# A change to a kernel

A Trainium2 kernel in raw Bass. Each change is traced through the code before it is run; then its result is given, and at the end why.

## The inputs

The reference program's inputs, by name, type and shape:

~~~text
L0_attn_x: float32 [4, 1024, 256]
L0_attn_W0: float32 [256, 256]
L0_attn_A_init: float32 [256, 8]
L0_attn_B_init: float32 [8, 256]
L0_attn_log_lr: float32 [256]
L0_attn_Wq: float32 [256, 256]
L0_attn_Wk: float32 [256, 256]
L0_attn_Wv: float32 [256, 256]
L0_attn_Wo: float32 [256, 256]
L0_attn_Wg: float32 [256, 256]
L0_attn_ln_g: float32 [256]
L0_attn_ln_b: float32 [256]
L0_attn_ls_g: float32 [256]
L0_ffn_gate_w: float32 [16, 256]
L0_ffn_Wg: float32 [16, 512, 256]
L0_ffn_Wu: float32 [16, 512, 256]
L0_ffn_Wd: float32 [16, 256, 512]
L0_ffn_Ws_g: float32 [512, 256]
L0_ffn_Ws_u: float32 [512, 256]
L0_ffn_Ws_d: float32 [256, 512]
L1_attn_gamma: float32 [256]
L1_attn_beta: float32 [256]
L1_attn_Wq: float32 [256, 1024]
L1_attn_Wkv: float32 [256, 2048]
L1_attn_Wo: float32 [1024, 256]
L1_ffn_Wr: float32 [8, 256]
L1_ffn_br: float32 [8]
L1_ffn_Wl1: float32 [8, 256, 1024]
L1_ffn_bl1: float32 [8, 1024]
L1_ffn_Wl2: float32 [8, 512, 256]
L1_ffn_bl2: float32 [8, 256]
L1_ffn_biases_N: float32 [8]
~~~

## The kernel

This version passes the check below. Parts that the changes do not touch are left out, as marked.

~~~python
from contextlib import ExitStack
import numpy as np
import concourse.bass as bass
from concourse import mybir
F32 = mybir.dt.float32
F32R = mybir.dt.float32r
I32 = mybir.dt.int32
U32 = mybir.dt.uint32
ALU = mybir.AluOpType
ACT = mybir.ActivationFunctionType
AX = mybir.AxisListType.X
ds = bass.ds
P = 128
B, T, C = 4, 1024, 256
N = B * T
NT = N // P
KC = C // P
CH = 512
# ... lines 19 to 28 left out
TB = T // P
QKV = 3 * 2 * DH
SCALE = DH ** -0.5
E1, H1, TOP = 8, 512, 2
KH = H1 // P
SLOT_TILES = N * TOP // P + E1
SLOTS = SLOT_TILES * P
class Steps:
    def __init__(self, eng, sem, per_turn=None):
        self.eng, self.sem, self.per_turn = eng, sem, per_turn
# ... lines 39 to 44 left out
    def done(self, ins):
        ins.then_inc(self.sem, 1)
        self.k += 1
    def wait(self):
        at = self.base + self.k
        self.eng.wait_ge(self.sem, at if self.turn is None else self.turn * self.per_turn + at)
class Scope:
    def __init__(self, nc, name, ctx):
        self.nc, self.name, self.ctx, self.held = nc, name, ctx, []
        ctx.callback(self.release)
    def sb(self, name, cols, dt=F32, rows=P):
        return self.ctx.enter_context(self.nc.sbuf_tensor(f"{self.name}_{name}", [rows, cols], dt))
    def banks(self):
        ps = self.ctx.enter_context(self.nc.psum_tensor(f"{self.name}_ps", [P, 8 * CH], F32))
        self.all_banks = ps[:, :]
        return [ps[:, i * CH:(i + 1) * CH] for i in range(8)]
    def sem(self, name):
        self.held.append(self.nc.alloc_semaphore(f"{self.name}_{name}"))
        return self.held[-1]
    def release(self):
        if self.held:
            self.nc.clear_and_free_semaphores(self.held)
            self.nc.all_engine_barrier()
    def sems(self, name, n=2):
        return [self.sem(f"{name}{i}") for i in range(n)]
# ... lines 70 to 73 left out
class Norm:
    def __init__(self, s, name):
        self.stats = s.sb(name + "_stats", NT * 6)
        self.mean, self.var, self.rstd, self.t, self.u, self.std = (s.sb(f"{name}_{x}", NT) for x in ("mean", "var", "rstd", "t", "u", "std"))
        self.var_ready, self.std_ready = s.sem(name + "_var_ready"), s.sem(name + "_std_ready")
# ... lines 79 to 106 left out
def normalize(nc, name, d, first):
    with ExitStack() as ctx:
        s = Scope(nc, name, ctx)
        n_exp = E0 if first else E1
        x = s.sb("x", NT * C)
        stage = [s.sb(f"stage{u}", TC * C) for u in range(2)]
        ident = s.sb("ident", P)
# ... lines 114 to 116 left out
        logT = s.sb("logT", N, rows=n_exp)
# ... lines 118 to 124 left out
        consts = s.sem("consts")
        x_in = s.sems("x_in", 8)
        dve_steps = s.sem("dve_steps")
        x_added = s.sem("x_added")
        loaded, squashed, gated = s.sems("loaded"), s.sems("squashed"), s.sems("gated")
# ... lines 130 to 132 left out
        stored = s.sems("stored")
        log_ps, log_sb = s.sems("log_ps"), s.sems("log_sb")
        x_stored = s.sem("x_stored")
        logs_stored = s.sem("logs_stored")
        H = NCH // 2
        with nc.Block() as block:
            @block.sync
            def _(sp):
                sp.dma_start(ident[:, :], d.ident).then_inc(consts, 16)
                sp.dma_start(gate_w[:, :], d.gate_w[name]).then_inc(consts, 16)
                sp.dma_start(gain[:, :], d.gain[name]).then_inc(consts, 16)
                sp.dma_start(off[:, :], d.off[name]).then_inc(consts, 16)
                for g in range(NCH):
                    sp.dma_start(tiles(x[:, g * TC * C:(g + 1) * TC * C]), rows_of(d.x, g)).then_inc(x_in[g], 16)
                if not first:
                    with sp.Fori(0, H) as i:
                        for u in range(2):
                            sp.wait_ge(gated[u], i)
                            sp.dma_start(tiles(sg[u][:, :]), rows_of(d.s, i * 2 + u)).then_inc(loaded[u], 16)
                            sp.dma_start(tiles(zg[u][:, :]), rows_of(d.z, i * 2 + u)).then_inc(loaded[u], 16)
                    sp.wait_ge(x_added, NCH)
                    sp.dma_start(d.x2.rearrange("(t p) c -> p t c", p=P), tiles(x[:, :], NT)).then_inc(x_stored, 16)
                with sp.Fori(0, H) as i:
                    for u in range(2):
                        sp.wait_ge(stage_ready[u], i + 1)
                        sp.dma_start(rows_of(d.xn[name], i * 2 + u), tiles(stage[u][:, :])).then_inc(stored[u], 16)
                if not first:
                    with sp.Fori(0, H) as i:
                        for u in range(2):
                            sp.wait_ge(turned_sb[u], KC * H + KC * (i + 1))
                            for c in range(KC):
                                sp.dma_start(d.hT1[c * P:(c + 1) * P, ds(i * T + u * CH, CH)],
                                             turned[u][:, c * CH:(c + 1) * CH]).then_inc(stored[u], 16)
# ... lines 166 to 169 left out
                for u in range(2):
                    sp.wait_ge(stored[u], 16 * H * (1 if first else 1 + KC))
# ... lines 172 to 174 left out
            def _(dve):
# ... lines 176 to 203 left out
                with dve.Fori(0, H) as i:
                    st.loop(i, 2 * 2 * TC)
                    for u in range(2):
                        dve.wait_ge(turned_ps[u], KC * i)
                        dve.wait_ge(stored[u], 16 * i)
# ... lines 209 to 228 left out
                with dve.Fori(0, H) as i:
                    st.loop(i, 2 * TC)
                    for u in range(2):
                        dve.wait_ge(turned_ps[u], KC * H + KC * i)
                        dve.wait_ge(stored[u], 16 * H)
# ... lines 234 to 241 left out
            def _(pe):
                pe.wait_ge(consts, 64)
                def turn(i, u, sweep):
                    pe.wait_ge(stage_ready[u], i + 1 + sweep * H)
                    for c in range(KC):
                        pe.wait_ge(turned_sb[u], KC * (i + sweep * H))
                        for t in range(TC):
                            last = pe.transpose(ps[2 * u + c][:, t * P:(t + 1) * P],
                                                stage[u][:, t * C + c * P:t * C + (c + 1) * P], ident[:, :])
                        last.then_inc(turned_ps[u], 1)
                with pe.Fori(0, H) as i:
                    for u in range(2):
                        turn(i, u, 0)
                        pe.wait_ge(turned_sb[u], KC * (i + 1))
                        pe.wait_ge(log_sb[u], i)
                        for c in range(KC):
                            src = turned[u][:, c * CH:(c + 1) * CH]
                            last = pe.matmul(ps[4 + u][0:n_exp, :], gate_w[:, c * n_exp:(c + 1) * n_exp], src,
                                             start=c == 0, stop=c == KC - 1)
                        last.then_inc(log_ps[u], 1)
                with pe.Fori(0, H) as i:
                    for u in range(2):
                        turn(i, u, 1)
            @block.scalar
            def _(act):
                if not first:
                    with act.Fori(0, H) as i:
                        for u in range(2):
                            act.wait_ge(loaded[u], 32 * (i + 1))
# ... lines 271 to 284 left out
                act.wait_ge(consts, 64)
                with act.Fori(0, H) as i:
                    for u in range(2):
                        if not first:
                            act.wait_ge(stored[u], 16 * H + 16 * KC * i)
                        for c in range(KC):
                            act.wait_ge(turned_ps[u], KC * H + KC * i + c + 1)
                            dst = d.hT[:, ds(i * (2 * CH) + c * N + u * CH, CH)] if first else turned[u][:, c * CH:(c + 1) * CH]
                            act.activation(dst, ps[2 * u + c], ACT.Identity, scale=gain[:, c:c + 1], bias=off[:, c:c + 1]).then_inc(turned_sb[u], 1)
def bcast(ap, n):
    return ap.unsqueeze(2).to_broadcast([ap.shape[0], ap.shape[1], n])
def first_layer(nc, d):
    with ExitStack() as ctx:
        s = Scope(nc, "l0", ctx)
# ... lines 299 to 302 left out
        a_t, b_t = s.sb("a_t", C, rows=RANK), s.sb("b_t", C, rows=RANK)
# ... lines 304 to 306 left out
        ident = s.sb("ident", P)
        row0 = s.sb("row0", 1, rows=B * E0)
        logT = s.sb("logT", N, rows=E0)
        probs, top1 = s.sb("probs", NT * E0), s.sb("top1", NT)
        work = s.sb("work", T, rows=B * E0)
        best, best_at = s.sb("best", 8, rows=B * E0), s.sb("best_at", 8, U32, rows=B * E0)
        picks_w, picks_at = s.sb("picks_w", CAP, rows=B * E0), s.sb("picks_at", CAP, rows=B * E0)
# ... lines 314 to 321 left out
        consts, router_in = s.sem("consts"), s.sem("router_in")
        prep, prep_ps = s.sem("prep"), s.sem("prep_ps")
        lr_exp = s.sem("lr_exp")
        rt_ps, rt_dve, rt_act, rows_ps, rows_sb = (s.sem(x) for x in ("rt_ps", "rt_dve", "rt_act", "rows_ps", "rows_sb"))
        picked, picks_ps = s.sem("picked"), s.sem("picks_ps")
        k_ps, v_ps, y_ps, q_ps, g_ps, o_ps, ffn_ps, dn_ps = (s.sem(x) for x in ("k_ps", "v_ps", "y_ps", "q_ps", "g_ps", "o_ps", "ffn_ps", "dn_ps"))
        k_done, y_done, th_done, gel_done, dn_done = (s.sem(x) for x in ("k_done", "y_done", "th_done", "gel_done", "dn_done"))
        v_read, q_read, o_done, hid_done, s_done = (s.sem(x) for x in ("v_read", "q_read", "o_done", "hid_done", "s_done"))
        dve_steps = s.sem("dve_steps")
# ... lines 331 to 334 left out
        with nc.Block() as block:
            @block.sync
            def _(sp):
                sp.dma_start(logT[:, :], d.logT["n0"]).then_inc(router_in, 16)
                sp.dma_start(ident[:, :], d.ident).then_inc(router_in, 16)
                for dst, src in ((a_t, d.w["A"]), (b_t, d.w["B"]), (w0, d.w["W0"]), (wo, d.w["Wo"]), (ls, d.w["ls"]),
                                 (lr_at, d.w["lr"]), (wk, d.w["Wk"]), (wv, d.w["Wv"]), (sg, d.w["Ws_g"]), (su, d.w["Ws_u"]),
                                 (sd, d.w["Ws_d"]), (wq, d.w["Wq"]), (wg, d.w["Wg"]), (pos, d.pos), (row0, d.row0)):
                    sp.dma_start(dst[:, :], src).then_inc(consts, 16)
                with sp.Fori(0, HB) as i:
                    for u in range(2):
                        sp.wait_ge(s_out[u], 16 * i)
                        sp.dma_start(tiles(xr[u][:, :]), rows_of(d.xn["n0"], i * 2 + u)).then_inc(xr_in[u], 16)
                    for u in range(2):
                        sp.wait_ge(z_made[u], i + 1)
                        sp.dma_start(rows_of(d.z, i * 2 + u), tiles(z_st[u][:, :])).then_inc(z_out[u], 16)
                        sp.wait_ge(s_made[u], i + 1)
                        sp.dma_start(rows_of(d.s, i * 2 + u), tiles(xr[u][:, :])).then_inc(s_out[u], 16)
                for u in range(2):
                    sp.wait_ge(z_out[u], 16 * HB)
                    sp.wait_ge(s_out[u], 16 * HB)
            @block.tensor
            def _(pe):
                pe.wait_ge(router_in, 32)
                for t in range(NT):
                    b, j = t // TB, t % TB
                    at = (j * B + b) * E0
                    last = pe.transpose(ps[4][:, at:at + E0], logT[:, t * P:(t + 1) * P], ident[0:E0, 0:E0])
                last.then_inc(rt_ps, 1)
                pe.wait_ge(consts, 16 * N_CONST)
# ... lines 365 to 368 left out
                for j in range(TB):
                    bank = 6 + j // 4
                    last = pe.transpose(ps[bank][0:B * E0, (j % 4) * P:(j % 4 + 1) * P], probs[:, j * B * E0:(j + 1) * B * E0], ident[:, :])
# ... lines 372 to 431 left out
                pe.transpose(ps[4][:, 0:B * E0], picks_at[:, :], ident[0:B * E0, 0:B * E0])
                pe.transpose(ps[4][:, B * E0:2 * B * E0], picks_w[:, :], ident[0:B * E0, 0:B * E0]).then_inc(picks_ps, 1)
            @block.scalar
            def _(act):
                act.wait_ge(rt_act, 1)
                act.activation(probs[:, :], probs[:, :], ACT.Exp).then_inc(rt_act, 1)
                act.wait_ge(consts, 16 * N_CONST)
# ... lines 439 to 468 left out
            def _(dve):
# ... lines 470 to 563 left out
def experts(nc, d):
    with ExitStack() as ctx:
        s = Scope(nc, "ex", ctx)
        wg, wu, wd = ([s.sb(f"{n}{u}", w) for u in range(2)] for n, w in (("wg", KC * F0), ("wu", KC * F0), ("wd", KF * C)))
        ident = s.sb("ident", P)
        rows = [s.sb(f"rows{u}", B, I32) for u in range(2)]
# ... lines 570 to 575 left out
        consts, picked, go = s.sem("consts"), s.sem("picked"), s.sem("go")
        w_in, gathered, scattered = s.sems("w_in"), s.sems("gathered"), s.sems("scattered")
        t_ps, xt_done, ffn_ps, gel_done, hid_done, dn_ps, eo_done = (s.sem(x) for x in ("t_ps", "xt_done", "ffn_ps", "gel_done", "hid_done", "dn_ps", "eo_done"))
        HE = E0 // 2
        with nc.Block() as block:
            @block.sync
            def _(sp):
                sp.dma_start(ident[:, :], d.ident).then_inc(consts, 16)
                def load(e, u):
                    sp.dma_start(wg[u][:, :], d.w["eg"][ds(e * P, P), :]).then_inc(w_in[u], 16)
                    sp.dma_start(wu[u][:, :], d.w["eu"][ds(e * P, P), :]).then_inc(w_in[u], 16)
                    sp.dma_start(wd[u][:, :], d.w["ed"][ds(e * P, P), :]).then_inc(w_in[u], 16)
                for u in range(2):
                    load(u, u)
                with sp.Fori(0, HE - 1) as i:
                    for u in range(2):
                        e = i * 2 + u
                        sp.wait_ge(dn_ps, 2 * e + 2)
                        load(e + 2, u)
            @block.gpsimd
            def _(pool):
                by_expert = d.slot_row[:, :].rearrange("p (b e) -> p b e", b=B)
                def gather(i, u):
                    pool.wait_ge(scattered[u], 16 * B * i)
                    pool.tensor_copy(rows[u][:, :].unsqueeze(2), by_expert[:, :, ds(i * 2 + u, 1)]).then_inc(picked, 1)
# ... lines 601 to 603 left out
                    for b in range(B):
                        pool.indirect_dma_start(out=xg[u][:, b * C:(b + 1) * C], out_offset=None, in_=d.xn["n0"],
                                                in_offset=bass.IndirectOffsetOnAxis(ap=rows[u][:, b:b + 1], axis=0)).then_inc(gathered[u], 16)
                def scatter(i, u):
# ... lines 608 to 610 left out
                    for b in range(B):
                        pool.indirect_dma_start(out=d.z, out_offset=bass.IndirectOffsetOnAxis(ap=rows[u][:, b:b + 1], axis=0),
# ... lines 613 to 626 left out
            def _(pe):
                def turn(i, u):
# ... lines 629 to 631 left out
                    for c in range(KC):
                        for b in range(B):
                            last = pe.transpose(ps[c][:, b * P:(b + 1) * P], xg[u][:, b * C + c * P:b * C + (c + 1) * P], ident[:, :])
# ... lines 635 to 654 left out
                pe.wait_ge(consts, 16)
# ... lines 656 to 662 left out
            def _(act):
                def turned(e, u):
                    for c in range(KC):
                        act.wait_ge(t_ps, KC * e + c + 1)
                        act.activation(xT[u][c][:, :], ps[c], ACT.Copy).then_inc(xt_done, 1)
                def gelus(e):
                    for f in range(KF):
                        act.wait_ge(ffn_ps, KF * e + f + 1)
                        act.activation(gel[f % 2][:, :], ps[2 + 2 * (f % 2)], ACT.Gelu).then_inc(gel_done, 1)
                turned(0, 0)
                with act.Fori(0, HE - 1) as i:
                    for u in range(2):
                        gelus(i * 2 + u)
                        turned(i * 2 + u + 1, 1 - u)
                gelus(E0 - 2)
                turned(E0 - 1, 1)
                gelus(E0 - 1)
            @block.vector
            def _(dve):
                with dve.Fori(0, HE) as i:
                    for u in range(2):
                        e = i * 2 + u
                        for f in range(KF):
                            dve.wait_ge(gel_done, KF * e + f + 1)
                            dve.tensor_tensor(out=hid[f][:, :], in0=gel[f % 2][:, :], in1=ps[3 + 2 * (f % 2)], op=ALU.mult).then_inc(hid_done, 1)
                        dve.wait_ge(scattered[u], 16 * B * i)
                        for b in range(B):
                            if b % 2 == 0:
                                dve.wait_ge(dn_ps, 2 * e + b // 2 + 1)
                            dve.tensor_scalar(eo[u][:, b * C:(b + 1) * C], ps[6 + b // 2][:, (b % 2) * C:(b % 2 + 1) * C],
                                              d.slot_w[:, ds(b * E0 + e, 1)], None, ALU.mult).then_inc(eo_done, 1)
UNITS = 2 * TB
LAG = 4
QW = 2 * P
BF16 = mybir.dt.bfloat16
def pair_plan(now, follow):
# ... lines 699 to 701 left out
    def turned_operands(count):
        nonlocal x
        for _ in range(count if follow else 0):
            add("X", x)
            x += 1
    if now:
        for n in range(LAG, UNITS + LAG):
# ... lines 709 to 713 left out
            if follow and n - LAG < TB:
# ... lines 715 to 722 left out
    else:
        for n in range(TB):
# ... lines 725 to 735 left out
def attention(nc, d):
    with ExitStack() as ctx:
        s = Scope(nc, "at", ctx)
# ... lines 739 to 741 left out
        cos, sin = s.sb("cos", TB * 2 * DH), s.sb("sin", TB * 4 * DH)
        ident = s.sb("ident", P)
# ... lines 744 to 746 left out
        parts = s.sb("parts", TB * 12 * DH)
        qT = [[s.sb(f"qT{u}{e}", T, F32R) for e in range(2)] for u in range(2)]
        kT = [[[s.sb(f"kT{u}{e}{o}", T, F32R) for o in range(2)] for e in range(2)] for u in range(2)]
        v = [s.sb(f"v{u}", TB * 2 * DH) for u in range(2)]
# ... lines 751 to 754 left out
        y, y_stage = s.sb("y", TB * C), s.sb("y_stage", TB * C)
# ... lines 756 to 758 left out
            at = n % 2 * 2 * CH
            return s.all_banks[:, at:at + (n // 2 + 1) * P]
        consts, bf_done = s.sem("consts"), s.sem("bf_done")
        h_in, y_out = s.sem("h_in"), s.sem("y_out")
        w_in = s.sems("w_in")
        qkv_ps, qkv_read, rot_done, hi_done, lo_done = (s.sem(x) for x in ("qkv_ps", "qkv_read", "rot_done", "hi_done", "lo_done"))
        s_ps, max_done, exp_done, inv_done, norm_done = (s.sem(x) for x in ("s_ps", "max_done", "exp_done", "inv_done", "norm_done"))
# ... lines 766 to 771 stand in the diff
        def run(eng, act_on, end=lambda b: None):
            act_on(FIRST_PLAN[0], -1, -1, 1)
            with eng.Fori(0, B - 1) as b:
                with eng.Fori(0, PAIRS // 2) as i:
                    for u in range(2):
                        act_on(BOTH[0], b * PAIRS + (i * 2 + u), i * 2 + u, u)
                end(b)
            it = (B - 1) * PAIRS
# ... lines 780 to 791 left out
        with nc.Block() as block:
            @block.sync
            def _(sp):
                for dst, src in ((ident, d.ident), (mask, d.mask), (wo, d.w["wo1"]), (cos, d.cos), (sin, d.sin)):
                    sp.dma_start(dst[:, :], src).then_inc(consts, 16)
                def open_sequence(b):
                    for c in range(KC):
                        sp.dma_start(h[:, c * T:(c + 1) * T], d.hT1[c * P:(c + 1) * P, ds(b * T, T)]).then_inc(h_in, 16)
                    sp.wait_ge(h_in, (b + 1) * (16 * KC))
                    for u in range(2):
                        sp.dma_start(w[u][:, :], d.w["qkv"][u * P:(u + 1) * P, :]).then_inc(w_in[u], 16)
                def other_weights(b):
                    with sp.Fori(0, PAIRS // 2 - 1) as i:
                        for u in range(2):
                            sp.wait_ge(qkv_ps, (b * PAIRS + (i * 2 + u + 1)) * TB)
                            sp.dma_start(w[u][:, :], d.w["qkv"][ds(i * (2 * P) + (2 + u) * P, P), :]).then_inc(w_in[u], 16)
                def store(b):
# ... lines 809 to 814 stand in the diff
                    open_sequence(b + 1)
# ... lines 816 to 821 stand in the diff
                pe.wait_ge(consts, 16 * 5)
                pe.wait_ge(bf_done, 2)
                def act_on(plan, it, pr, u):
                    r, nx = ring_uses(plan, it), it + 1
                    last_x = max([us[0] for k_, n_, us in plan if k_ == "X"], default=0) + 1
                    for kind, n, uses in plan:
                        if kind == "A":
                            if n == 0:
                                pe.wait_ge(w_in[1 - u], (it + u) * 8 + 16)
                            pe.wait_ge(qkv_read, nx * TB + n)
# ... lines 832 to 835 left out
                        elif kind == "X":
                            m, half = n % 6, n // 6
                            pe.wait_ge(lo_done, nx * TB + 4 * (half + 1))
                            bank = uses[0] % 2
                            pe.wait_ge(read[bank], r + uses[0] // 2)
                            for t in range(4):
                                src = part(4 * half + t, m if m < 2 else 2 + (m - 2) // 2, int(m in (3, 5)))
                                last = pe.transpose(ring[bank][:, t * P:(t + 1) * P], src, ident[:, :])
# ... lines 844 to 862 left out
                        elif kind == "T":
                            pe.wait_ge(norm_done, it * UNITS + n + 1)
                            for j, use in enumerate(uses):
                                bank = use % 2
                                pe.wait_ge(read[bank], r + use // 2)
                                for k in range(4 * j, min(4 * j + 4, n // 2 + 1)):
                                    last = pe.transpose(ring[bank][:, (k - 4 * j) * P:(k - 4 * j + 1) * P],
                                                        p[n % LAG][:, k * P:(k + 1) * P], ident[:, :])
# ... lines 871 to 893 left out
            def _(act):
                act.wait_ge(consts, 16 * 5)
                act.activation(ident_b[:, :], ident[:, :], ACT.Copy).then_inc(bf_done, 1)
                act.activation(mask_b[:, :], mask[:, :], ACT.Copy).then_inc(bf_done, 1)
                def act_on(plan, it, pr, u):
# ... lines 899 to 904 left out
                    for kind, n, uses in plan:
# ... lines 906 to 909 left out
                        elif kind == "T":
                            quarter, q = n // 4, n // 2 % 2
                            for j, use in enumerate(uses):
# ... lines 913 to 915 left out
                                dst = pT[quarter][n % 2][:, k0 * QW:k1 * QW].rearrange("p (k c) -> p k c", c=QW)[:, :, q * P:(q + 1) * P]
                                act.activation(dst, ring[bank][:, 0:(k1 - k0) * P].rearrange("p (k c) -> p k c", c=P), ACT.Copy).then_inc(read[bank], 1)
# ... lines 918 to 920 left out
                        elif kind == "X":
# ... lines 922 to 924 left out
                            dst = qT[1 - u][m] if m < 2 else kT[1 - u][(m - 2) // 2][m % 2]
                            act.activation(dst[:, half * CH:(half + 1) * CH], ring[bank], ACT.Copy).then_inc(read[bank], 1)
# ... lines 927 to 933 left out
            def _(pool):
                def act_on(plan, it, pr, u):
                    nx = it + 1
                    def rotate(n):
                        pool.wait_ge(lo_done, nx * TB + max(n - 1, 0))
                        pool.wait_ge(qkv_read, nx * TB + n + 1)
                        pool.tensor_tensor(out=rot[n % 2][:, :], in0=t1[n % 2][:, :], in1=t2[n % 2][:, :], op=ALU.add).then_inc(rot_done, 1)
                    def low(n):
                        pool.wait_ge(hi_done, nx * TB + n + 1)
                        x4 = rot[n % 2][:, :].rearrange("p (m c) -> p m c", m=4)
                        p4 = tile_parts(n)
                        pool.tensor_tensor(out=p4[:, :, 1, :], in0=x4, in1=p4[:, :, 0, :], op=ALU.subtract).then_inc(lo_done, 1)
                    if plan is not LAST[0]:
                        for n in range(TB + 1):
                            if n < TB:
                                rotate(n)
                            if n >= 1:
                                low(n - 1)
                run(pool, act_on)
# ... lines 953 to 962 stand in the diff
                    dve.memset(y[:, :], 0.0).then_inc(y_zero, 1)
                    dve.wait_ge(y_zero, b + 2)
                def act_on(plan, it, pr, u):
                    r, nx = ring_uses(plan, it), it + 1
                    alone = plan is FIRST_PLAN[0]
                    def invert(of, n):
                        dve.wait_ge(exp_done, of * UNITS + n + 1)
# ... lines 970 to 973 left out
                    def high(n):
                        dve.wait_ge(rot_done, nx * TB + n + 1)
                        x4 = rot[n % 2][:, :].rearrange("p (m c) -> p m c", m=4).unsqueeze(2).to_broadcast([P, 4, 2, DH])
                        dve.tensor_copy(tile_parts(n)[:, :, 0:3:2, :].bitcast(F32R), x4).then_inc(hi_done, 1)
                    for kind, n, uses in plan:
                        if kind in "SN":
# ... lines 980 to 989 left out
                            if n == TB + LAG and plan is not LAST[0]:
                                high(TB - 1)
                        elif kind == "A":
                            dve.wait_ge(qkv_ps, nx * TB + n + 1)
# ... lines 994 to 1004 left out
                            if alone and n == TB - 1:
# ... lines 1006 to 1016 left out
def route(nc, d):
    with ExitStack() as ctx:
        s = Scope(nc, "rt", ctx)
        W = NT * E1
        ident, before, ones = s.sb("ident", P), s.sb("before", P), s.sb("ones", P)
        logT = s.sb("logT", N, rows=E1)
        br, bias, rank = s.sb("br", E1), s.sb("bias", E1), s.sb("rank", E1)
# ... lines 1024 to 1031 left out
        cnt, cnt_i, til, end, off = s.sb("cnt", E1), s.sb("cnt_i", E1, I32), s.sb("til", E1), s.sb("end", E1), s.sb("off", E1)
# ... lines 1033 to 1035 left out
        consts, log_in, xn_in = s.sem("consts"), s.sem("log_in"), s.sem("xn_in")
        tok_ps, less_max, expd, masks, counted, steps, slots_done, sent = (s.sem(x) for x in (
            "tok_ps", "less_max", "expd", "masks", "counted", "steps", "slots_done", "sent"))
        def te(ap):
            return ap[:, :].rearrange("p (t e) -> p t e", e=E1)
        def et(ap):
            return ap[:, :].rearrange("p (e t) -> p e t", t=NT)
        def over_t(ap):
            return ap[:, :].unsqueeze(1).to_broadcast([P, NT, E1])
        with nc.Block() as block:
            @block.sync
            def _(sp):
                sp.dma_start(logT[:, :], d.logT["n1"]).then_inc(log_in, 16)
                for dst, src in ((ident, d.ident), (before, d.before), (br, d.w["br"]), (bias, d.w["bias"]), (rank, d.rank), (tile_no, d.tile_no)):
                    sp.dma_start(dst[:, :], src).then_inc(consts, 16)
                sp.dma_start(tiles(xn[:, :], NT), d.xn["n1"].rearrange("(t p) c -> p t c", p=P)).then_inc(xn_in, 16)
            @block.gpsimd
            def _(pool):
                pool.wait_ge(xn_in, 16)
                pool.wait_ge(slots_done, 1)
                for k in range(TOP):
                    for t in range(NT):
                        pool.indirect_dma_start(out=d.xd, out_offset=bass.IndirectOffsetOnAxis(ap=d.tok_slot[:, k * NT + t:k * NT + t + 1], axis=0),
                                                in_=xn[:, t * C:(t + 1) * C], in_offset=None).then_inc(sent, 16)
                pool.wait_ge(sent, 16 * TOP * NT)
            @block.tensor
            def _(pe):
                pe.wait_ge(log_in, 16)
                pe.wait_ge(consts, 16 * 6)
                for t in range(NT):
                    last = pe.transpose(ps[0][:, t * E1:(t + 1) * E1], logT[:, t * P:(t + 1) * P], ident[0:E1, 0:E1])
                last.then_inc(tok_ps, 1)
                pe.wait_ge(masks, 1)
                pe.matmul(ps[1][:, 0:W], before[:, :], both[:, :], start=True, stop=True)
                pe.matmul(ps[2][:, 0:W], ones[:, :], both[:, :], start=True, stop=True).then_inc(counted, 1)
            @block.scalar
            def _(act):
                act.wait_ge(less_max, 1)
                act.activation(w[:, :], w[:, :], ACT.Exp).then_inc(expd, 1)
            @block.vector
            def _(dve):
# ... lines 1077 to 1081 left out
                dve.wait_ge(consts, 16 * 6)
                do(dve.memset(ones[:, :], 1.0))
                do(dve.tensor_tensor(out=te(sc), in0=ps[0][:, 0:W].rearrange("p (t e) -> p t e", e=E1), in1=over_t(br), op=ALU.add))
                st.done(dve.tensor_tensor(out=te(bi), in0=te(sc), in1=over_t(bias), op=ALU.add))
                do(dve.tensor_reduce(out=top[:, :], in_=te(sc), axis=AX, op=ALU.max))
                dve.tensor_tensor(out=te(w), in0=te(sc), in1=bcast(top[:, :], E1), op=ALU.subtract).then_inc(less_max, 1)
                for k in range(TOP):
                    do(dve.tensor_reduce(out=sums[:, :], in_=te(bi), axis=AX, op=ALU.max))
                    do(dve.tensor_tensor(out=te(tmp), in0=te(bi), in1=bcast(sums[:, :], E1), op=ALU.is_equal))
                    do(dve.tensor_tensor(out=te(tmp), in0=te(tmp), in1=over_t(rank), op=ALU.mult))
                    do(dve.tensor_reduce(out=sums[:, :], in_=te(tmp), axis=AX, op=ALU.max))
                    do(dve.tensor_tensor(out=te(m[k]), in0=over_t(rank), in1=bcast(sums[:, :], E1), op=ALU.is_equal))
# ... lines 1094 to 1099 left out
                do(dve.tensor_tensor(out=te(w), in0=te(w), in1=bcast(sums[:, :], E1), op=ALU.mult))
# ... lines 1101 to 1108 left out
                do(dve.tensor_copy(et(tot), ps[2][:, 0:W].rearrange("p (t e) -> p e t", e=E1)))
# ... lines 1110 to 1116 left out
                do(dve.tensor_tensor_scan(out=end[:, :], data0=line[:, 0:E1], data1=til[:, :], initial=0.0, op0=ALU.mult, op1=ALU.add))
# ... lines 1118 to 1121 left out
                do(dve.tensor_tensor(out=te(slot), in0=ps[1][:, 0:W].rearrange("p (t e) -> p t e", e=E1),
# ... lines 1123 to 1128 left out
                dve.wait_ge(steps, st.k)
                dve.nop().then_inc(slots_done, 1)
                do(dve.memset(eid[0][:, :], 0.0))
                for e in range(E1 - 1):
                    do(dve.scalar_tensor_tensor(out=eid[(e + 1) % 2][:, :], in0=tile_no[:, :], scalar=end[:, e:e + 1], in1=eid[e % 2][:, :],
                                                op0=ALU.is_ge, op1=ALU.add))
                do(dve.tensor_copy(d.tile_expert[:, :], eid[(E1 - 1) % 2][:, :]))
# ... lines 1136 to 1151 stand in the diff
        L = SLOT_TILES
        IN_LOOP = (L - 2) // 2
        assert L % 2 == 0
        def run(eng, step):
            step(0, 0, True, False)
            with eng.Fori(0, IN_LOOP) as i:
                for u in range(2):
                    step(i * 2 + 1 + u, 1 - u, False, False)
            step(L - 1, 1, False, True)
        def expert_of(eng, j):
            return eng.value_load(d.tile_expert[0:1, ds(j, 1)], min_val=0, max_val=E1 - 1)
# ... lines 1163 to 1170 stand in the diff
                    sp.wait_ge(y_done, j + 1)
                    sp.dma_start(d.yd[ds(j * P, P), :], yo[u][:, :]).then_inc(y_out[u], 16)
                load(0, 0)
                load(1, 1)
                with sp.Fori(0, IN_LOOP) as i:
                    for u in range(2):
                        sp.wait_ge(xt_ps, i * 2 + u + 1)
                        load(i * 2 + u + 2, u)
                        store(i * 2 + u, u)
                store(L - 2, 0)
                store(L - 1, 1)
                for u in range(2):
                    sp.wait_ge(y_out[u], 16 * (L // 2))
            @block.tensor
            def _(pe):
                pe.wait_ge(consts, 16 * 5)
                def turn(j, u, n):
                    pe.wait_ge(x_in[u], n)
                    pe.wait_ge(xt_done, j)
                    for c in range(KC):
                        last = pe.transpose(ps[5][:, c * P:(c + 1) * P], xs[u][:, c * P:(c + 1) * P], ident[:, :])
                    last.then_inc(xt_ps, 1)
                def step(j, u, first, last_one):
                    e = expert_of(pe, j)
                    def half(o, bank, signal):
                        for k in range(KC):
                            last = pe.matmul(bank, xT[u][:, k * P:(k + 1) * P], w1[:, ds(e * (KC * 2 * H1) + (k * 2 + o) * H1, H1)],
                                             start=k == 0, stop=k == KC - 1)
                        last.then_inc(signal, 1)
                    def turn_hidden(j, u):
                        pe.wait_ge(hid_done, j + 1)
                        pe.wait_ge(ht_done, j)
                        for k in range(KH):
                            last = pe.transpose(ps[4][:, k * P:(k + 1) * P], hid[u][:, k * P:(k + 1) * P], ident[:, :])
                        last.then_inc(ht_ps, 1)
                    def down(j):
# ... lines 1207 to 1209 left out
                        for k in range(KH):
                            last = pe.matmul(ps[6][:, 0:C], hT[:, k * P:(k + 1) * P], w2[:, ds(f * (KH * C) + k * C, C)], start=k == 0, stop=k == KH - 1)
# ... lines 1212 to 1230 left out
            def _(act):
                def x_turned(j, u):
                    act.wait_ge(xt_ps, j + 1)
                    act.activation(xT[u][:, :], ps[5][:, 0:C], ACT.Copy).then_inc(xt_done, 1)
                def h_turned(j):
                    act.wait_ge(ht_ps, j + 1)
                    act.activation(hT[:, :], ps[4], ACT.Copy).then_inc(ht_done, 1)
                def step(j, u, first, last):
                    if not first:
                        h_turned(j - 1)
                    act.wait_ge(a_read, j + 1)
                    act.activation(gate[u][:, :], gate[u][:, :], ACT.Silu).then_inc(silu_done, 1)
                    if not last:
                        x_turned(j + 1, 1 - u)
                    else:
                        h_turned(j)
                x_turned(0, 0)
                run(act, step)
            @block.vector
            def _(dve):
                dve.wait_ge(consts, 16 * 5)
                def out(j, u, n):
                    e = expert_of(dve, j)
                    dve.wait_ge(y_out[u], n)
                    dve.wait_ge(y_ps, j + 1)
                    dve.tensor_tensor(out=yo[u][:, :], in0=ps[6][:, 0:C], in1=b2[:, ds(e * C, C)], op=ALU.add).then_inc(y_done, 1)
                def step(j, u, first, last):
                    e = expert_of(dve, j)
                    dve.wait_ge(a_ps, j + 1)
                    dve.tensor_tensor(out=gate[u][:, :], in0=ps[2 * u], in1=b1[:, ds(e * (2 * H1), H1)], op=ALU.add).then_inc(a_read, 1)
                    dve.wait_ge(b_ps, j + 1)
                    dve.tensor_tensor(out=up[u][:, :], in0=ps[2 * u + 1], in1=b1[:, ds(e * (2 * H1) + H1, H1)], op=ALU.add).then_inc(b_read, 1)
                    dve.wait_ge(b_read, j + 1)
                    dve.wait_ge(silu_done, j + 1)
                    dve.tensor_tensor(out=hid[u][:, :], in0=gate[u][:, :], in1=up[u][:, :], op=ALU.mult).then_inc(hid_done, 1)
                    if not first:
                        out(j - 1, 1 - u, (j - 2 + u) * 8)
                    if last:
                        out(j, u, (j - u) * 8)
                run(dve, step)
def combine(nc, d):
    with ExitStack() as ctx:
        s = Scope(nc, "fin", ctx)
        y = [[s.sb(f"y{u}{k}", TC * C) for k in range(TOP)] for u in range(2)]
        x, a, th = ([s.sb(f"{n}{u}", TC * C) for u in range(2)] for n in ("x", "a", "th"))
        gathered, loaded, z_done, th_done, out_done, stored = (s.sems(x) for x in ("gathered", "loaded", "z_done", "th_done", "out_done", "stored"))
        steps = s.sem("steps")
        with nc.Block() as block:
            @block.gpsimd
            def _(pool):
                for g in range(NCH):
                    u = g % 2
                    pool.wait_ge(th_done[u], g // 2)
                    pool.wait_ge(stored[u], 16 * (g // 2))
                    for t in range(TC):
                        for k in range(TOP):
                            at = k * NT + g * TC + t
                            pool.indirect_dma_start(out=y[u][k][:, t * C:(t + 1) * C], out_offset=None, in_=d.yd,
                                                    in_offset=bass.IndirectOffsetOnAxis(ap=d.tok_slot[:, at:at + 1], axis=0)).then_inc(gathered[u], 16)
            @block.sync
            def _(sp):
                with sp.Fori(0, NCH // 2) as i:
                    for u in range(2):
                        sp.wait_ge(stored[u], 16 * i)
                        sp.dma_start(tiles(x[u][:, :]), rows_of(d.x2, i * 2 + u)).then_inc(loaded[u], 16)
                        sp.dma_start(tiles(a[u][:, :]), rows_of(d.y, i * 2 + u)).then_inc(loaded[u], 16)
                    for u in range(2):
                        sp.wait_ge(out_done[u], i + 1)
                        sp.dma_start(rows_of(d.out, i * 2 + u), tiles(x[u][:, :])).then_inc(stored[u], 16)
                for u in range(2):
                    sp.wait_ge(stored[u], 16 * (NCH // 2))
            @block.scalar
            def _(act):
                with act.Fori(0, NCH // 2) as i:
                    for u in range(2):
                        act.wait_ge(z_done[u], (i + 1))
                        act.activation(th[u][:, :], y[u][1][:, :], ACT.Tanh, scale=0.5).then_inc(th_done[u], 1)
            @block.vector
            def _(dve):
                st = Steps(dve, steps)
                with dve.Fori(0, NCH // 2) as i:
                    st.loop(i, 2 * (TC + 2))
                    for u in range(2):
# ... lines 1314 to 1323 left out
                        ins.then_inc(z_done[u], 1)
                        dve.wait_ge(loaded[u], 32 * (i + 1))
                        dve.wait_ge(z_done[u], i + 1)
                        st.done(dve.tensor_tensor(out=a[u][:, :], in0=y[u][1][:, :], in1=a[u][:, :], op=ALU.mult))
                        dve.wait_ge(th_done[u], i + 1)
                        st.wait()
                        st.done(dve.scalar_tensor_tensor(out=a[u][:, :], in0=th[u][:, :], scalar=1.0, in1=a[u][:, :], op0=ALU.add, op1=ALU.mult))
# ... lines 1331 to 1353 stand in the diff
    def scratch(name, shape):
        return nc.dram_tensor(name, shape, F32, kind="Internal").ap()
    d.xn = {n: scratch("xn_" + n, [N, C]) for n in ("n0", "n1")}
    d.logT = {"n0": scratch("logT_n0", [E0, N]), "n1": scratch("logT_n1", [E1, N])}
    d.s, d.z, d.x2, d.y = (scratch(n, [N, C]) for n in ("s_rows", "z_rows", "x2_rows", "y_rows"))
    d.hT1 = scratch("hT1_cols", [C, N])
    d.xd, d.yd = scratch("slot_in", [SLOTS, C]), scratch("slot_out", [SLOTS, C])
    with ExitStack() as kept:
        k = Scope(nc, "kept0", kept)
        d.slot_row, d.slot_w = k.sb("slot_row", E0 * B, I32), k.sb("slot_w", E0 * B)
        with ExitStack() as wide:
            w = Scope(nc, "wide", wide)
            d.xnT, d.hT = w.sb("xnT", KC * N), w.sb("hT", KC * N)
            normalize(nc, "n0", d, True)
            first_layer(nc, d)
        experts(nc, d)
    normalize(nc, "n1", d, False)
    attention(nc, d)
    with ExitStack() as kept:
# ... lines 1373 to 1381 stand in the diff
    from concourse.bass_utils import run_bass_kernel_spmd
    def cols(a):
        rows, m = a.shape
        return a.reshape(rows // P, P, m).transpose(1, 0, 2).reshape(P, rows // P * m)
    def each(a):
        return np.concatenate([cols(m) for m in a], 1)
    def every(a):
# ... lines 1389 to 1391 left out
    w = {
# ... lines 1393 to 1398 left out
        "w1": each(f1["Wl1"]), "w2": each(f1["Wl2"]), "bl1": every(f1["bl1"]), "bl2": every(f1["bl2"]),
# ... lines 1400 to 1405 left out
    def rotary(lo, hi, heads):
        head = np.concatenate([lo, hi], 1)
        return each([np.concatenate([head * SCALE] * heads + [head] * heads, 1)[t * P:(t + 1) * P] for t in range(TB)]).astype(np.float32)
    tables = {
        "ident": np.eye(P, dtype=np.float32),
# ... lines 1411 to 1415 left out
        "rank": every(np.arange(E1, 0, -1, dtype=np.float32)),
# ... lines 1417 to 1430 left out
    d.ident, d.pos, d.row0, d.cos, d.sin, d.mask = t["ident"], t["pos"], t["row0"], t["cos"], t["sin"], t["mask"]
    d.before, d.rank, d.tile_no = t["before"], t["rank"], t["tile_no"]
# ... lines 1433 to 1436 left out
~~~

## The check

Each version is built for the chip and then run in the instruction-level simulator with its race detector on. The run must end, and the outputs must be finite and agree with the reference within bounds. A version can fail by a data race, a semaphore race, a deadlock, NaN or inf, wrong values, a read of memory that it has not written, or a refusal by the build. The simulator fills memory that was never written with NaN and refuses most reads of bytes that still belong to an earlier tile. The race detector takes semaphore waits and drains, with what follows from them, as order. Queue order serves between TensorE's matmuls and transposes, except in the row-tile case below; on another engine it does not order a compute instruction's write after an earlier compute instruction's read, whatever the distance. It also counts as data races, when nothing orders them, two engines on one PSUM bank and 32-partition quadrant, reads included; two matmuls from different row tiles of one tiling mode into one bank and quadrant; and two Pool instructions in which different Q7 cores both read or both write the same 16 partitions, the cores being counted from each operand's start partition. A wait on an engine's compute instruction covers its earlier compute instructions. Most reads of SBUF or PSUM bytes last written under another tensor's name are refused, padding included.

## Change 1, to the kernel above

~~~diff
--- before.py
+++ after.py
@@ -766,6 +766,8 @@
         full, read = s.sems("full"), s.sems("read")
         o_ps, o_done = s.sem("o_ps"), s.sem("o_done")
         y_staged, y_zero = s.sem("y_staged"), s.sem("y_zero")
+        zeros_made, slots_zeroed = s.sem("zeros_made"), s.sem("slots_zeroed")
+        ZERO_PARTS = SLOTS * C // (P * TB * C)
         FIRST_PLAN, BOTH, LAST = pair_plan(False, True), pair_plan(True, True), pair_plan(True, False)
         R_FIRST, R_PAIR = FIRST_PLAN[1] // 2, BOTH[1] // 2
         assert LAST[1] == BOTH[1] - 12 and not BOTH[1] % 2 and not FIRST_PLAN[1] % 2
@@ -809,6 +811,9 @@
                     sp.wait_ge(y_staged, b + 1)
                     sp.dma_start(d.y[ds(b * T, T), :].rearrange("(t p) c -> p t c", p=P), tiles(y_stage[:, :], TB)).then_inc(y_out, 16)
                 open_sequence(0)
+                sp.wait_ge(zeros_made, 1)
+                for j in range(ZERO_PARTS):
+                    sp.dma_start(d.xd[j * TB * P:(j + 1) * TB * P, :].rearrange("(p r) c -> p (r c)", p=P), y_stage[:, :]).then_inc(slots_zeroed, 16)
                 with sp.Fori(0, B - 1) as b:
                     other_weights(b)
                     sp.wait_ge(qkv_ps, (b + 1) * (PAIRS * TB))
@@ -816,6 +821,7 @@
                     store(b)
                 other_weights(B - 1)
                 store(B - 1)
+                sp.wait_ge(slots_zeroed, 16 * ZERO_PARTS)
                 sp.wait_ge(y_out, 16 * B)
             @block.tensor
             def _(pe):
@@ -953,10 +959,12 @@
             @block.vector
             def _(dve):
                 dve.wait_ge(consts, 16 * 5)
+                dve.memset(y_stage[:, :], 0.0).then_inc(zeros_made, 1)
                 dve.memset(y[:, :], 0.0).then_inc(y_zero, 1)
                 def end(b):
                     for x in range(2):
                         dve.wait_ge(read[x], (b + 1) * (PAIRS * R_PAIR) + R_FIRST - (6 if isinstance(b, int) else 0))
+                    dve.wait_ge(slots_zeroed, 16 * ZERO_PARTS)
                     dve.wait_ge(y_out, b * 16)
                     dve.tensor_copy(y_stage[:, :], y[:, :]).then_inc(y_staged, 1)
                     dve.wait_ge(y_staged, b + 1)
@@ -1136,16 +1144,13 @@
 def moe(nc, d):
     with ExitStack() as ctx:
         s = Scope(nc, "moe", ctx)
-        w1, w2 = s.sb("w1", E1 * KC * 2 * H1), s.sb("w2", E1 * KH * C)
-        b1, b2 = s.sb("b1", E1 * 2 * H1), s.sb("b2", E1 * C)
-        ident = s.sb("ident", P)
+        w1, w2, b1, b2, ident, consts = d.moe_w1, d.moe_w2, d.moe_b1, d.moe_b2, d.moe_ident, d.moe_in
         xs = [s.sb(f"xs{u}", C) for u in range(2)]
         xT = [s.sb(f"xT{u}", C) for u in range(2)]
         gate, up, hid = ([s.sb(f"{n}{u}", H1) for u in range(2)] for n in ("gate", "up", "hid"))
         hT = s.sb("hT", H1)
         yo = [s.sb(f"yo{u}", C) for u in range(2)]
         ps = s.banks()
-        consts = s.sem("consts")
         x_in, y_out = s.sems("x_in"), s.sems("y_out")
         xt_ps, xt_done, a_ps, b_ps, a_read, silu_done, b_read, hid_done, ht_ps, ht_done, y_ps, y_done = (s.sem(x) for x in (
             "xt_ps", "xt_done", "a_ps", "b_ps", "a_read", "silu_done", "b_read", "hid_done", "ht_ps", "ht_done", "y_ps", "y_done"))
@@ -1163,8 +1168,6 @@
         with nc.Block() as block:
             @block.sync
             def _(sp):
-                for dst, src in ((ident, d.ident), (w1, d.w["w1"]), (w2, d.w["w2"]), (b1, d.w["bl1"]), (b2, d.w["bl2"])):
-                    sp.dma_start(dst[:, :], src).then_inc(consts, 16)
                 def load(j, u):
                     sp.dma_start(xs[u][:, :], d.xd[ds(j * P, P), :]).then_inc(x_in[u], 16)
                 def store(j, u):
@@ -1331,23 +1334,6 @@
                         st.wait()
                         dve.scalar_tensor_tensor(out=x[u][:, :], in0=a[u][:, :], scalar=0.5, in1=x[u][:, :], op0=ALU.mult, op1=ALU.add).then_inc(out_done[u], 1)
                 st.end(NCH // 2)
-def zero_slots(nc, d):
-    with ExitStack() as ctx:
-        s = Scope(nc, "zero", ctx)
-        PARTS = 8
-        z = s.sb("z", SLOTS * C // P // PARTS)
-        made, stored = s.sem("made"), s.sem("stored")
-        with nc.Block() as block:
-            @block.vector
-            def _(dve):
-                dve.memset(z[:, :], 0.0).then_inc(made, 1)
-            @block.sync
-            def _(sp):
-                sp.wait_ge(made, 1)
-                for j in range(PARTS):
-                    rows = SLOTS // PARTS
-                    sp.dma_start(d.xd[j * rows:(j + 1) * rows, :].rearrange("(p r) c -> p (r c)", p=P), z[:, :]).then_inc(stored, 16)
-                sp.wait_ge(stored, 16 * PARTS)
 class Arrays:
     pass
 def build(nc, d):
@@ -1373,9 +1359,13 @@
         k = Scope(nc, "kept1", kept)
         d.tok_slot, d.tok_w = k.sb("tok_slot", TOP * NT, I32), k.sb("tok_w", TOP * NT)
         d.tile_expert = k.sb("tile_expert", SLOT_TILES, I32)
-        zero_slots(nc, d)
-        route(nc, d)
-        moe(nc, d)
+        with ExitStack() as weights:
+            k = Scope(nc, "moe_in", weights)
+            d.moe_w1, d.moe_w2 = k.sb("w1", E1 * KC * 2 * H1), k.sb("w2", E1 * KH * C)
+            d.moe_b1, d.moe_b2, d.moe_ident = k.sb("b1", E1 * 2 * H1), k.sb("b2", E1 * C), k.sb("ident", P)
+            d.moe_in = k.sem("loaded")
+            route(nc, d)
+            moe(nc, d)
         combine(nc, d)
 def kernel(**inputs):
     from concourse import bacc
~~~

### Trace

1. The hunks, in order.
- Attention, first hunk: adds semaphores `zeros_made` and `slots_zeroed`, and the constant `ZERO_PARTS = SLOTS * C // (P * TB * C)`.
- Attention `sync`, after `open_sequence(0)`: adds a wait on `zeros_made` and `ZERO_PARTS` stores from `y_stage` to `d.xd`.
- Attention `sync`, at the end: adds a wait on `slots_zeroed`.
- Attention `vector`: adds a memset of `y_stage` that increments `zeros_made`. `end(b)` gains a wait on `slots_zeroed`.
- `moe` head: `w1, w2, b1, b2, ident, consts` become `d.moe_*`, and the local tensors and semaphore go.
- `moe` `sync`: the loop of five loads that incremented `consts` goes.
- `zero_slots` is deleted.
- `build`: the call to `zero_slots` goes. A new Scope `moe_in` allocates five tensors and the semaphore `loaded` around `route` and `moe`.

2. Attention constants. `SLOT_TILES` = 4096*2/128 + 8 = 72, so `SLOTS` = 9216. `TB` = 1024/128 = 8. `ZERO_PARTS` = 9216*256/(128*8*256) = 9. Part j covers rows j*1024 to (j+1)*1024. Part 0 is 0..1023, part 4 is 4096..5119 and part 8 is 8192..9215, which is exactly the last slot row. Rearranged by `"(p r) c -> p (r c)"`, each part is [128, 8*256 = 2048], and `y_stage` has `TB * C` = 2048 columns. The shapes match and the whole of `d.xd` is covered.

3. Is `y_stage` written before the zero stores read it? DVE runs `dve.memset(y_stage[:, :], 0.0).then_inc(zeros_made, 1)`, and sync waits with `sp.wait_ge(zeros_made, 1)` before the first store. The increment is on the memset itself, so the read follows the write.

4. Can `end(b)` overwrite `y_stage` while a zero store still reads it? `slots_zeroed` gets 9*16 = 144, and `dve.wait_ge(slots_zeroed, 16 * ZERO_PARTS)` waits for 144, which is the full total. The Trainium skill (DMA: Bandwidth & Descriptors) warns that several DMAs in flight on one semaphore make intermediate values meaningless. Only the full sum is waited on here, so all nine have landed. For b = 0 the copy comes after that wait. For b = 1 and b = 3 the same value already holds, since nothing clears the semaphore in between. The memset and the first `tensor_copy` are ordered through memset, `zeros_made`, the stores and `slots_zeroed`.

5. Could the new waits form a cycle in attention? Sync sends the five constants and runs `open_sequence(0)`, whose only wait is on `h_in`. It then waits on `zeros_made`. DVE reaches its memset after only `dve.wait_ge(consts, 16 * 5)`, whose five loads were issued before that point. Sync then issues nine stores without further waits and enters `other_weights(0)`. DVE meets its 144 wait only in `end(0)`, which is after the stores are issued. No cycle arises.

6. Are the new semaphores safe at release? `zeros_made` reaches 1 and sync has waited for it. Sync ends with `sp.wait_ge(slots_zeroed, 16 * ZERO_PARTS)`, so no DMA increment is outstanding at the clear.

7. Is `d.xd` zeroed before `route` scatters into it? The stores finish inside attention by that same final sync wait, and `release` ends with `nc.all_engine_barrier()`. The scatters in `route` come later, after further waits of their own. Deleting `zero_slots` takes its private `made` and `stored` waits with it, and nothing else names them. That move closes.

8. Space while `route` runs. `w1` has 8*2*2*512 = 16384 columns, 64 KiB. `w2` has 8*4*256 = 8192 columns, 32 KiB. `b1` has 8192 columns, 32 KiB, `b2` has 2048 columns, 8 KiB, and `ident` takes 0.5 KiB. Together they hold 136.5 KiB. `xn` must hold NT*C = 8192 columns, 32 KiB, and `logT` is 16 KiB, giving 184.5 KiB. The skill's SBUF page gives about 208 KiB usable. The printed W-wide arrays (`sc`, `bi`, `w`, `tmp`, `m[k]`, `both`, `tot`, `slot`) are 256 columns, 1 KiB each, and the rest are small. The declarations are partly left out, so the sum cannot be finished exactly. The printed names leave roughly 10 KiB or more.

9. Space in `moe`: the 136.5 KiB moves from a local scope to an outer one. `xs`, `xT` and `yo` add 2 KiB each, `gate`/`up`/`hid` 12 KiB and `hT` 2 KiB, so about 157 KiB fits.

10. Who writes `d.moe_w1` and its neighbours, and who increments `d.moe_in`? The removed lines were `for dst, src in ((ident, d.ident), (w1, d.w["w1"]), ...): sp.dma_start(dst[:, :], src).then_inc(consts, 16)`. The added lines in `build` only allocate: `k.sb("w1", ...)` and `d.moe_in = k.sem("loaded")`. No added line contains a `dma_start` into these tensors. The `route` sync block is printed and holds `logT`, six tables on its own `consts`, and `xn`, with nothing for `moe_*`. `route` has its own semaphore named `consts`, so its 96 does not count for `d.moe_in`.

11. Could an unprinted line do it? The names `d.moe_*` are created by this diff, and unprinted lines are unchanged ones of a kernel that lacked those names. A hidden load into them would therefore be a line of the diff, and there is none. In `moe`, the name `consts` is the only other route to the semaphore, and its load loop was the removed one.

12. Follow the value through `moe`. `consts` is `d.moe_in`, at 0. Tensor begins with `pe.wait_ge(consts, 16 * 5)` and needs 80. Vector begins with `dve.wait_ge(consts, 16 * 5)` and needs 80. Neither passes.
- Scalar runs `x_turned(0, 0)`, which waits for `xt_ps` at 1. Only PE's `turn` increments that.
- Sync issues `load(0, 0)` and `load(1, 1)`, enters the loop at i = 0, u = 0, and waits for `xt_ps` at 1. It stops there too.

All four engines wait, and no outstanding DMA increments `d.moe_in`, because the two loads signal `x_in`. The stop holds on every schedule.

13. Would never-written weights be read first? Every matmul on `w1` or `w2` and every add of `b1` or `b2` sits behind those 80 waits. The read never happens, so the hang precedes it.

14. Weighing. The attention part of the change closes in counts, order and coverage. The weights' loads were taken out of `moe` and not placed anywhere, so a wait for 80 on a semaphore that stays at 0 is certain. A refusal for space during `route` is the only thing that could come earlier, and the printed sizes leave room. The forecast is a hang in `moe`.

Verdict before the run: it deadlocks (chance of passing: 2 in 100).

### Result

The version deadlocked.

~~~text
DeadlockException: Deadlock detected!
simulate(): machine quiescent with 9 timeline(s) still parked — deadlock:
  The program has branches, so an instruction said to be still to come may never run.
  Core 0: PE is stuck at I-9084 (EventSemaphore, just before kernel.py:1194): moe_in_loaded (Sem100) is 0 and must be >= 80. Nothing found on this core adds to it under that name.
  Core 0: DVE is stuck at I-9515 (TensorLoad, kernel.py:1167): moe_in_loaded (Sem100) is 0 and must be >= 80. Nothing found on this core adds to it under that name.
  Core 0: PL is stuck at I-9740 (EventSemaphore, just before kernel.py:66): barrier_Pool_Activation_PE_DVE_SP_gather (Sem96) is 0 and must be >= 4. PE I-9733 (Drain, just after kernel.py:1214) would add 1, but comes 138 instructions after I-9084, where PE is stuck; 19 more instructions would add to it.
  Core 0: ACT is stuck at I-9471 (Activation, kernel.py:1237): moe_xt_ps (Sem105) is 0 and must be >= 1. PE I-9086 (Matmult, kernel.py:1194) would add 1, but comes 2 instructions after I-9084, where PE is stuck; 3 more instructions would add to it.
  Core 0: SP is stuck at I-10444 (FusedRegOps, just before kernel.py:1172): moe_xt_ps (Sem105) is 0 and must be >= 1. PE I-9086 (Matmult, kernel.py:1194) would add 1, but comes 2 instruct
~~~

## Trying a fix

Steps 10 and 12 found it: PE and DVE each need `moe_in_loaded` at 80 and it is 0; ACT, and SP in the last line, which is cut off, wait for `moe_xt_ps` behind PE. The repair supplies five loads, in `route`, where the outer scope leaves room to prefetch.

~~~diff
--- before.py
+++ after.py
@@ -1058,4 +1058,6 @@
                     sp.dma_start(dst[:, :], src).then_inc(consts, 16)
                 sp.dma_start(tiles(xn[:, :], NT), d.xn["n1"].rearrange("(t p) c -> p t c", p=P)).then_inc(xn_in, 16)
+                for dst, src in ((d.moe_ident, d.ident), (d.moe_w1, d.w["w1"]), (d.moe_w2, d.w["w2"]), (d.moe_b1, d.w["bl1"]), (d.moe_b2, d.w["bl2"])):
+                    sp.dma_start(dst[:, :], src).then_inc(d.moe_in, 16)
             @block.gpsimd
             def _(pool):
~~~

Five loads of 16 give exactly the 80 that PE and DVE wait for, and those waits cover every use of the weights. The tensors and `moe_in_loaded` outlive `route`, whose release clears only its own semaphores. No space is added, since the allocations already built. The remaining risk is a fault in `moe` or `combine` that the hang hid, or a complaint about loads still in flight across the barrier; both look small. Chance of passing: 90 in 100.

The patched version passed the check.

The run confirms that, with the five loads in `route`, the whole kernel passes, so `moe` and `combine` hid no second fault that this check sees; the patched version was not run on a chip. The patch cures the fault: it fills the five tensors as well as raising the count. It gives up no part of the change and adds no wait, and the loads still go out before `moe`.

## Why change 1 failed

A wait can pass only if the increments issued for its semaphore add up to at least the count it asks for. The rule comes from the kernel's own `wait_ge` and `then_inc` lines. Before the change, `moe`'s sync block met it by itself, with five loads on the scope's own `consts`.

A wait that nothing can satisfy would hang a chip too; the Trainium skill (Debugging Trainium Hangs) lists an unsatisfiable set of semaphore waits among the usual causes of a hang.

The trace in hindsight. The trace's forecast was right, and by the true cause; steps 10 and 12 decided it.

Step 12 is incomplete, not false: the four engines it names do wait, and the message adds a fifth, the Pool engine, stuck at the barrier semaphore with 0 of 4.

Step 8 rested on left-out declarations and gave only a rough remainder. The result settles that doubt, since the build went through and the stop came in `moe`. The attention part, steps 2 to 7, stands unchanged in the patched version, which passed; that bears out its waits and coverage under the check.

To carry over. When a change hoists buffers and their semaphore out of a block, check that every removed load that is still needed reappears with its increment where it does not itself stand behind the waits that need it, and that the increments add up to at least the value the remaining waits ask for.
